# A change to a kernel

A Trainium2 kernel in raw Bass. Each change is traced through the code before it is run; then its result is given, and at the end why.

## The inputs

From the reference program:

~~~python
kernel_name = 'mk_xattn_ffn_d2_seqx_r4_b1fe95'
~~~

The reference program's inputs, by name, type and shape:

~~~text
x: float32 [4, 512, 256]
ctx_1024: float32 [4, 1024, 256]
mask_BxS2_bk0: bool [4, 1024]
L0_xattn_ln_x_g: float32 [256]
L0_xattn_ln_x_b: float32 [256]
L0_xattn_ln_l_g: float32 [256]
L0_xattn_ln_l_b: float32 [256]
L0_xattn_q_gamma: float32 [64]
L0_xattn_k_gamma: float32 [64]
L0_xattn_W_q: float32 [256, 256]
L0_xattn_W_kv: float32 [256, 512]
L0_xattn_W_out: float32 [256, 256]
L0_xattn_b_out: float32 [256]
L0_ffn_gate_w: float32 [16, 256]
L0_ffn_w_gate: float32 [16, 256, 128]
L0_ffn_w_up: float32 [16, 256, 128]
L0_ffn_w_down: float32 [16, 128, 256]
L0_ffn_ws_gate: float32 [256, 128]
L0_ffn_ws_up: float32 [256, 128]
L0_ffn_ws_down: float32 [128, 256]
L1_ffn_ln1_weight: float32 [256]
L1_ffn_ln1_bias: float32 [256]
L1_ffn_ln2_weight: float32 [256]
L1_ffn_ln2_bias: float32 [256]
L1_ffn_qkv_weight: float32 [384, 256]
L1_ffn_proj_weight: float32 [256, 256]
L1_ffn_router_weight: float32 [16, 256]
L1_ffn_moe_w1: float32 [16, 512, 256]
L1_ffn_moe_w2: float32 [16, 256, 512]
~~~

## The kernel

This version passes the check below. Parts that the changes do not touch are left out, as marked.

~~~python
from contextlib import ExitStack
import numpy as np
import concourse.bass as bass
from concourse import mybir
F32 = mybir.dt.float32
F32R = mybir.dt.float32r
F16 = mybir.dt.float16
I32 = mybir.dt.int32
U32 = mybir.dt.uint32
U8 = mybir.dt.uint8
ALU = mybir.AluOpType
ACT = mybir.ActivationFunctionType
AX = mybir.AxisListType
P = 128
B, S, D = 4, 512, 256
KC = D // P
TB = S // P
NT = B * TB
SC = 1024
CTB = SC // P
H0, DH0 = 4, 64
NPAIR = H0 // 2
KT0 = TB + CTB
NG = B * 3
E = 16
M0 = 128
F1 = 512
FC1 = F1 // P
NSLOT0 = (2 * NT * P + E * (P - 1)) // P
CAP1 = -(-(NT * P * 2 * 5) // (E * 4))
RT1 = -(-CAP1 // P)
NSLOT1 = E * RT1
H1, KV1, DH1 = 16, 4, 16
NRING = 6
NXG = 4
NYG = 4
RSQRT_SEED = float(0x5F3759DF)
BIG = 1e30
COLS = ("ln_x_g0", "ln_x_g1", "ln_x_b0", "ln_x_b1", "ln_l_g0", "ln_l_g1", "ln_l_b0", "ln_l_b1",
# ... lines 40 to 46 stand in the diff
def bc(ap, axis, n):
    a = ap.unsqueeze(axis)
    shape = list(a.shape)
    shape[axis] = n
    return a.broadcast_to(shape)
class BankRing:
    def __init__(self, banks, n, unit_done, evacuated):
        self.banks, self.n, self.unit_done, self.evac = banks, n, unit_done, evacuated
        self.unit = {}
    def take(self, pe, key):
        u = len(self.unit)
        self.unit[key] = u
        if u >= self.n:
            pe.wait_ge(self.evac[u % self.n], u // self.n)
        return self.bank(key)
    def bank(self, key):
        return self.banks[:, self.unit[key] % self.n, :]
    def done(self, key):
        return self.unit[key] + 1
    def evacuated(self, key):
        return self.evac[self.unit[key] % self.n]
    def wait_done(self, eng, key):
        eng.wait_ge(self.unit_done, self.done(key))
    def wait_evacuated(self, eng, key):
        eng.wait_ge(self.evacuated(key), self.unit[key] // self.n + 1)
def build(nc, a, out):
    ctx = ExitStack()
    with ctx:
        def sb(name, shape, dt=F32):
            return ctx.enter_context(nc.sbuf_tensor(name, shape, dt))
        def sem(name):
            return ctx.enter_context(nc.semaphore(name))
# ... lines 79 to 82 left out
        before = sb("before", [P, P], F16)
# ... lines 84 to 129 left out
        def place(at, name, shape, dt=F32):
            size = int(np.prod(shape[1:])) * {F16: 2, U8: 1}.get(dt, 4)
            t = nc.alloc_sbuf_tensor_at(name, shape, dt, offset=at[0])
            at[0] += -(-size // 32) * 32
            assert at[0] <= arena, (name, at[0], arena)
            return t
        at = [-(-base // 64) * 64]
# ... lines 137 to 141 left out
        qkv_w = place(at, "qkv_w", [P, KC, QKV])
# ... lines 143 to 172 left out
        at = [phase_at]
# ... lines 174 to 178 left out
        at = [ctx_at]
# ... lines 180 to 184 left out
        xg2 = place(at, "xg2", [P, NXG, D])
        assert at[0] <= work_at
        at = [work_at]
        un = place(at, "un", [P, B, D])
        uT = place(at, "uT", [P, KC, B * P])
        cprob = place(at, "cprob", [P, 2, SC])
        cprobT = place(at, "cprobT", [P, 2, SC])
        csum = place(at, "csum", [P, 3, 4])
        cmax = place(at, "cmax", [P, 2, 4])
        dn = place(at, "dn", [P, B, D])
        dT = place(at, "dT", [P, KC, B * P])
        hid = place(at, "hid", [P, 2, B, D])
        l_n = place(at, "l_n", [P, B, D])
        lT = place(at, "lT", [P, KC, B * P])
        qkv = place(at, "qkv", [P, B, QKV])
        prod = place(at, "prod", [P, B, D])
        at = [hT_at]
        att_s = place(at, "att_s", [P, B, H1, B])
        att_d = place(at, "att_d", [P, B, H1, B])
# ... lines 204 to 209 stand in the diff
        e_gu = place(at, "e_gu", [P, KC, E, 2 * M0])
        e_dn = place(at, "e_dn", [P, E, D])
        xg = place(at, "xg", [P, NXG, D])
        xgT = place(at, "xgT", [P, 3, D])
        silu = place(at, "silu", [P, 2, M0])
        up = place(at, "up", [P, 2, M0])
        mid = place(at, "mid", [P, 2, M0])
        midT = place(at, "midT", [P, 2, P])
        ysb = place(at, "ysb", [P, 3, D])
        ring_psum = ctx.enter_context(nc.psum_tensor("ring_psum", [P, NRING, 512], F32))
        acc_psum = ctx.enter_context(nc.psum_tensor("acc_psum", [P, 2, 512], F32))
        h_rows = nc.dram_tensor("h_rows", (NT * P, D), F32).ap()
        l_rows = nc.dram_tensor("l_rows", (NT * P, D), F32).ap()
        y2_rows = nc.dram_tensor("y2_rows", (E * CAP1, D), F32).ap()
        y_rows = nc.dram_tensor("y_rows", (NSLOT0 * P, D), F32).ap()
        x_loaded = [sem(f"x_loaded{b}") for b in range(B)]
        ctx_loaded = [sem(f"ctx_loaded{i}") for i in range(2)]
        small_loaded = sem("small_loaded")
        wa_loaded = sem("wa_loaded")
# ... lines 229 to 234 left out
        ln_applied = sem("ln_applied")
# ... lines 236 to 247 left out
        picks_ready = sem("picks_ready")
        rrow_ready = sem("rrow_ready")
        rowhot_ready = sem("rowhot_ready")
        out_stored = sem("out_stored")
        e_loaded = sem("e_loaded")
        shared_mid = sem("shared_mid")
        shared_added = sem("shared_added")
        tilehot_ready = sem("tilehot_ready")
        eslot_ready = sem("eslot_ready")
        slots_ready = sem("slots_ready")
        gathered = [sem(f"gathered{i}") for i in range(NXG)]
        silu_ready = sem("silu_ready")
        y_stored = [sem(f"y_stored{i}") for i in range(3)]
        y_gathered = [sem(f"y_gathered{i}") for i in range(NYG)]
        combined = sem("combined")
        ctx_n_loaded = sem("ctx_n_loaded")
        ctx_t_loaded = sem("ctx_t_loaded")
        wd_loaded = sem("wd_loaded")
        cmax_ready = sem("cmax_ready")
# ... lines 267 to 272 stand in the diff
        rl_diff = sem("rl_diff")
        rl_exp = sem("rl_exp")
        picks2_ready = sem("picks2_ready")
        hots2_ready = sem("hots2_ready")
        slots2_ready = sem("slots2_ready")
        gathered2 = [sem(f"gathered2_{i}") for i in range(NXG)]
        w_loaded = [sem(f"w_loaded{i}") for i in range(NW)]
        y2_stored = [sem(f"y2_stored{i}") for i in range(3)]
        y2_gathered = [sem(f"y2_gathered{i}") for i in range(NYG)]
        finished = sem("finished")
        ring = BankRing(ring_psum, NRING, unit_done, evacuated)
        def col(name):
            i = COLS.index(name)
            return cols[:, i:i + 1]
        def row(name):
            o, n = ROWS[name]
            return rows[:, o:o + n]
        ln_order = [0, 1]
        for b in range(B):
            ln_order.append(3 * b + 2)
            if b + 1 < B:
                ln_order.append(3 * b + 3)
            if b:
                ln_order.append(("h", b - 1))
            if b + 1 < B:
                ln_order.append(3 * b + 4)
        ln_order.append(("h", B - 1))
        ln_order.append(("c", 0))
        for i in range(NSTEP):
            if i % B == 2 and i // B + 1 < TB:
# ... lines 303 to 310 stand in the diff
        def tile_of(n):
            return n % B * TB + n // B
# ... lines 313 to 318 stand in the diff
            def transposes(g):
                pe.wait_ge(ln_applied, ln_at[g] + 1)
                for k in range(KC):
                    bank = ring.take(pe, ("xT", g, k))
                    for t in range(TB):
                        last = pe.transpose(bank[:, t * P:(t + 1) * P], xn[:, g % 2, t, k * P:(k + 1) * P], ident[:, :])
                    last.then_inc(unit_done, 1)
            def projections(g):
                project_keys(g)
                project_rows(g)
            def project_keys(g):
                for k in range(KC):
                    ring.wait_evacuated(pe, ("xT", g, k))
                for p in range(NPAIR):
                    bank = ring.take(pe, ("kT", g, p))
                    for k in range(KC):
                        last = pe.matmul(bank, wkv[:, k, p * P:(p + 1) * P], xnT[:, g % 2, k, :],
                                         start=(k == 0), stop=(k == KC - 1))
                    last.then_inc(unit_done, 1)
# ... lines 338 to 402 left out
            def expert_norm_transposes(b):
                pe.wait_ge(ln_applied, ln_at["h", b] + 1)
# ... lines 405 to 540 left out
            def turn_tokens(key, ln_key, src):
                pe.wait_ge(ln_applied, ln_at[ln_key] + 1)
                for k in range(KC):
                    bank = ring.take(pe, key + (k,))
                    for s in range(B):
                        last = pe.transpose(bank[:, s * P:(s + 1) * P], src[:, s, k * P:(k + 1) * P], ident[:, :])
                    last.then_inc(unit_done, 1)
            def context_scores(n):
# ... lines 549 to 552 left out
                for half in range(2):
                    bank = ring.take(pe, ("cs", n, half))
                    for k in range(KC):
                        last = pe.matmul(bank, uT[:, k, s * P:(s + 1) * P], ctx_t[:, k, s, half * 512:(half + 1) * 512],
                                         start=(k == 0), stop=(k == KC - 1))
                    last.then_inc(unit_done, 1)
            def context_turn(n):
                for half in range(2):
                    ring.wait_evacuated(pe, ("cs", n, half))
                for half in range(2):
                    bank = ring.take(pe, ("cp", n, half))
                    for t in range(4):
                        o = half * 512 + t * P
                        last = pe.transpose(bank[:, t * P:(t + 1) * P], cprob[:, n % 2, o:o + P], ident[:, :])
                    last.then_inc(unit_done, 1)
            def context_values(n):
                for half in range(2):
                    ring.wait_evacuated(pe, ("cp", n, half))
                bank = ring.take(pe, ("co", n))
                for t in range(CTB):
                    last = pe.matmul(bank[:, 0:D], cprobT[:, n % 2, t * P:(t + 1) * P], ctx_n[:, n % B, t, :],
                                     start=(t == 0), stop=(t == CTB - 1))
                last.then_inc(unit_done, 1)
            def project_qkv(c):
                for k in range(KC):
                    ring.wait_evacuated(pe, ("dT", c, k))
                for s in range(B):
                    bank = ring.take(pe, ("qkv", c, s))
                    for k in range(KC):
                        last = pe.matmul(bank[:, 0:QKV], dT[:, k, s * P:(s + 1) * P], qkv_w[:, k, :],
                                         start=(k == 0), stop=(k == KC - 1))
                    last.then_inc(unit_done, 1)
            def turn_attention(c):
                pe.wait_ge(att_done, c + 1)
                for k in range(KC):
                    bank = ring.take(pe, ("oT", c, k))
                    for s in range(B):
                        last = pe.transpose(bank[:, s * P:(s + 1) * P], att_o[:, s, k * P:(k + 1) * P], ident[:, :])
                    last.then_inc(unit_done, 1)
            def project_out(c):
                for k in range(KC):
                    ring.wait_evacuated(pe, ("oT", c, k))
                for i in range(2):
                    bank = ring.take(pe, ("po", c, i))
                    for t in range(2):
                        for k in range(KC):
                            last = pe.matmul(bank[:, t * D:(t + 1) * D], dT[:, k, (2 * i + t) * P:(2 * i + t + 1) * P],
                                             proj_w[:, k, :], start=(k == 0), stop=(k == KC - 1))
                    last.then_inc(unit_done, 1)
            def router2(c):
                for k in range(KC):
                    ring.wait_evacuated(pe, ("lT", c, k))
                bank = ring.take(pe, ("rt", c))
                for s in range(B):
                    for k in range(KC):
                        last = pe.matmul(bank[:, s * E:(s + 1) * E], lT[:, k, s * P:(s + 1) * P], router_w[:, k, :],
                                         start=(k == 0), stop=(k == KC - 1))
                last.then_inc(unit_done, 1)
            turn_tokens(("uT", 0), ("c", 0), un)
            pe.wait_ge(ctx_t_loaded, 16 * KC * B)
            pe.wait_ge(ctx_n_loaded, 16 * 2 * B)
            pe.wait_ge(wd_loaded, 48)
            for i in range(NSTEP):
                if i < NT:
                    context_scores(i)
                if 1 <= i <= NT:
                    context_turn(i - 1)
                if 2 <= i <= NT + 1:
# ... lines 621 to 638 stand in the diff
            pe.matmul(bank[:, 0:NT * E], ones16[:, :], earlier[:, 0:NT, :].rearrange("p t e -> p (t e)"),
                      start=False, stop=True).then_inc(unit_done, 1)
            pe.wait_ge(hots2_ready, 1)
            slot_sources(("source", 1), NSLOT1)
            def expert_turn(e):
                for k in range(KC):
                    bank = ring.take(pe, ("eT", e, k))
                    for r in range(RT1):
                        s, n = e * RT1 + r, min(P, CAP1 - r * P)
                        if k == 0:
                            pe.wait_ge(gathered2[s % NXG], 16 * (s // NXG + 1))
                        last = pe.transpose(bank[:, r * P:r * P + n], xg2[0:n, s % NXG, k * P:(k + 1) * P], ident[0:n, 0:n])
                    last.then_inc(unit_done, 1)
            def expert_up(e):
                for k in range(KC):
                    ring.wait_evacuated(pe, ("eT", e, k))
                pe.wait_ge(w_loaded[e % NW], 32 * (e // NW + 1))
                for f in range(FC1):
                    bank = ring.take(pe, ("h1", e, f))
# ... lines 658 to 678 left out
        def _(sp):
# ... lines 680 to 685 left out
            def load_ctx(c):
                if c >= 2:
                    g = (c - 2) // 2 * 3 + (c - 2) % 2 + 1
                    sp.wait_ge(ln_applied, ln_at[g] + 1)
                sp.dma_start(ctx_in[:, c % 2, :, :],
                             a["ctx"][c // 2, (c % 2) * S:(c % 2 + 1) * S, :].rearrange("(t p) d -> p t d", p=P)).then_inc(ctx_loaded[c % 2], 16)
            def store_normalized(b):
                sp.wait_ge(ln_applied, ln_at["h", b] + 1)
# ... lines 694 to 712 left out
            for s in range(NSLOT0):
# ... lines 714 to 718 left out
                elif s % 2 == 0 and s // 2 < KC * B + 2 * B:
                    b, half = divmod(s // 2 - KC * B, 2)
                    sp.dma_start(ctx_n[:, b, half * 4:half * 4 + 4, :],
                                 a["ctx"][b, half * 512:half * 512 + 512, :].rearrange("(t p) d -> p t d", p=P)).then_inc(ctx_n_loaded, 16)
            def load_expert(e):
                if e == 0:
                    ring.wait_done(sp, ("co", NT - 1))
# ... lines 726 to 729 left out
            for c in range(TB):
# ... lines 731 to 733 left out
                sp.wait_ge(ln_applied, ln_at["l", c] + 1)
                sp.dma_start(l_rows.rearrange("(s c p) d -> p s c d", s=B, c=TB)[:, :, c, :], l_n[:, :, :]).then_inc(l_stored, 16)
# ... lines 736 to 747 left out
        def _(pool):
            count = [0]
            def link(ins):
                count[0] += 1
                ins.then_inc(pool_step, 1)
                pool.wait_ge(pool_step, count[0])
# ... lines 754 to 771 left out
            def add_bias(b):
                pool.wait_ge(ln_applied, ln_at[3 * b] + 1)
                pool.wait_ge(small_loaded, 48)
                xs = x[:, TB * b:TB * b + TB, :]
                pool.tensor_tensor(xs, xs, bc(row("b_out"), 1, TB), ALU.add).then_inc(bias_added, 1)
            def queries_twice(b):
# ... lines 778 to 780 left out
                pool.tensor_tensor(qdup[:, :, 1, :], qn[:, :, :].rearrange("p t (h e) -> p (t h) e", h=H0),
                                   bc(rq[:, :], 2, DH0), ALU.mult).then_inc(qdup_ready, 1)
# ... lines 783 to 801 left out
                pool.tensor_tensor(mid[:, t % 2, :], silu[:, t % 2, :], up[:, t % 2, :], ALU.mult).then_inc(shared_mid, 1)
                if t >= 2:
                    add_shared(pool, t - 2)
            for t in (NT - 2, NT - 1):
                add_shared(pool, t)
            pool.wait_ge(slots_ready, 1)
            pool.wait_ge(hn_stored, 16 * B)
            for s in range(NSLOT0):
                if s >= NXG:
                    ring.wait_done(pool, ("xgT", s - NXG))
                pool.indirect_dma_start(xg[:, s % NXG, :], None, h_rows,
                                        bass.IndirectOffsetOnAxis(ap=source[:, s:s + 1], axis=0)).then_inc(gathered[s % NXG], 16)
            for i in range(3):
                pool.wait_ge(y_stored[i], 16 * len(range(i, NSLOT0, 3)))
            def gather_results(n):
                if n >= NYG:
                    pool.wait_ge(combined, n - NYG + 1)
                for k in range(2):
                    pool.indirect_dma_start(yg[:, n % NYG, k, :], None, y_rows,
# ... lines 821 to 828 stand in the diff
                if s >= NXG:
                    ring.wait_done(pool, ("eT", (s - NXG) // RT1, KC - 1))
                n = min(P, CAP1 - s % RT1 * P)
                pool.indirect_dma_start(xg2[0:n, s % NXG, :], None, l_rows,
                                        bass.IndirectOffsetOnAxis(ap=source[0:n, s:s + 1], axis=0)).then_inc(gathered2[s % NXG], 16)
            for i in range(3):
                pool.wait_ge(y2_stored[i], 16 * len(range(i, NSLOT1, 3)))
            for t in range(NT):
                if t >= NYG:
                    pool.wait_ge(finished, t - NYG + 1)
                else:
                    pool.wait_ge(combined, NT)
                for k in range(2):
                    pool.indirect_dma_start(yg[:, t % NYG, k, :], None, y2_rows,
                                            bass.IndirectOffsetOnAxis(ap=slot_u[:, t, k:k + 1], axis=0)).then_inc(y2_gathered[t % NYG], 16)
        @block.scalar
        def _(act):
            act.dma_start(wkv[:, :, :], a["wkv"]).then_inc(wa_loaded, 16)
            act.dma_start(wq[:, :, :], a["wq"]).then_inc(wa_loaded, 16)
# ... lines 848 to 869 left out
            def copies(key, dst):
                ring.wait_done(act, key)
                act.activation(dst, ring.bank(key), ACT.Copy).then_inc(ring.evacuated(key), 1)
            def copies_part(key, dst, n):
                ring.wait_done(act, key)
                act.activation(dst, ring.bank(key)[:, 0:n], ACT.Copy).then_inc(ring.evacuated(key), 1)
            def values(g):
# ... lines 877 to 879 left out
                for i in range(2):
                    copies(("v", g, i), vals[:, gg * TB + 2 * i:gg * TB + 2 * i + 2, :].rearrange("p t d -> p (t d)"))
            def queries(b):
                if b:
                    act.wait_ge(qdup_ready, 2 * b)
                for i in range(2):
                    copies(("q", 3 * b, i), qn[:, 2 * i:2 * i + 2, :].rearrange("p t d -> p (t d)"))
# ... lines 887 to 905 left out
            def expert_norm_turned(b):
                for k in range(KC):
                    copies(("hT", b, k), hT[:, k, b * S:(b + 1) * S])
# ... lines 909 to 972 left out
                    if s >= 3:
                        act.wait_ge(y_stored[s % 3], 16 * (s // 3))
                    if s == 0:
                        act.wait_ge(shared_added, NT)
                    copies_part(("y", s), ysb[:, s % 3, :], D)
            for k in range(KC):
                copies(("uT", 0, k), uT[:, k, :])
            for i in range(NSTEP):
                if i < NT:
                    if i >= 2:
                        ring.wait_done(act, ("cp", i - 2, 1))
                        if i >= 3:
                            act.wait_ge(x2_done, i - 2)
                    act.wait_ge(cmax_ready, i + 1)
                    for half in range(2):
                        key = ("cs", i, half)
                        act.activation(cprob[:, i % 2, half * 512:(half + 1) * 512], ring.bank(key), ACT.Exp,
                                       bias=cmax[:, i % 2, 3:4], scale=CSCALE,
                                       accum_out=csum[:, i % 3, half:half + 1]).then_inc(ring.evacuated(key), 1)
# ... lines 992 to 1003 stand in the diff
                        if c >= 2:
                            ring.wait_done(act, ("po", c - 2, 1))
                        ring.wait_done(act, key)
                        act.activation(dT[:, k, :], ring.bank(key), ACT.Identity, bias=col(f"ln1_b{k}"),
                                       scale=col(f"ln1_w{k}")).then_inc(ring.evacuated(key), 1)
                if phase == 3 and 0 <= c - 1 < TB:
                    if c >= 2:
                        act.wait_ge(att_done, c - 1)
                    for s in range(B):
# ... lines 1013 to 1029 stand in the diff
            def expert_turned(e):
                key = ("eT", e, 0)
                if e >= 2:
                    ring.wait_done(act, ("h1", e - 2, FC1 - 1))
                copies_part(key, eT[:, e % 2, 0, :], CAP1)
            expert_turned(0)
            for e in range(E):
                for j in range(FC1):
                    key = ("h1", e, j)
                    if e >= 2:
                        ring.wait_done(act, ("h2", e - 2, RT1 - 1))
                    ring.wait_done(act, key)
                    act.activation(h1[:, e % 2, j, :], ring.bank(key)[:, 0:CAP1], ACT.Gelu_apprx_tanh).then_inc(ring.evacuated(key), 1)
                if e + 1 < E:
                    expert_turned(e + 1)
        @block.vector
        def _(dve):
            count = [0]
            turn = [0]
            def link(ins):
                count[0] += 1
                ins.then_inc(dve_step, 1)
                dve.wait_ge(dve_step, count[0])
            def rsqrt(dst, var, n, scale, floor, add):
# ... lines 1054 to 1057 left out
                for i in range(3):
                    link(dve.tensor_tensor(t, y, y, ALU.mult))
                    link(dve.scalar_tensor_tensor(t, t, -0.5, v, ALU.mult, ALU.mult))
                    last = dve.scalar_tensor_tensor(dst if i == 2 else y, t, 1.5, y, ALU.add, ALU.mult)
# ... lines 1062 to 1064 left out
            def normalize(key):
                i = ln_at[key]
                if isinstance(key, tuple) and key[0] == "l":
                    src = hid[:, key[1] % 2, :, :]
# ... lines 1069 to 1099 left out
                if kind == "a":
                    if key >= 2:
                        ring.wait_done(dve, ("xT", key - 2, 1))
                    dst = xn[:, key % 2, :, :]
                elif kind == "h":
                    dst = hn[:, 0, :, :]
# ... lines 1106 to 1108 left out
                else:
                    c = key[1]
                    dst = {"c": un, "d": dn, "l": l_n}[kind]
                    if key == ("c", 0):
                        ring.wait_done(dve, ("y", NSLOT0 - 1))
                    if c:
                        ring.wait_done(dve, ({"c": "uT", "d": "dT", "l": "lT"}[kind], c - 1, KC - 1))
                        if kind == "l":
                            dve.wait_ge(l_stored, 16 * c)
                for t in range(TB):
                    if kind == "l":
                        dve.scalar_tensor_tensor(dst[:, t, :], src[:, t, :], mv[:, i % 4, t, 0:1], row("ln2_w"), ALU.subtract, ALU.mult)
                    else:
                        last = dve.tensor_scalar(dst[:, t, :], src[:, t, :], mv[:, i % 4, t, 0:1], rstd[:, i % 4, t:t + 1],
                                                 ALU.subtract, ALU.mult)
                if kind == "l":
                    turned = dve.tensor_copy(lnt[:, 0, :], lnt[:, 1, :])
                    link(turned)
                    for t in range(TB):
                        last = dve.scalar_tensor_tensor(dst[:, t, :], dst[:, t, :], rstd[:, i % 4, t:t + 1], row("ln2_b"),
                                                        ALU.mult, ALU.add)
                last.then_inc(ln_applied, 1)
# ... lines 1131 to 1153 left out
            def key_norms(g, n):
                b, gg = divmod(g, 3)
                ring.wait_evacuated(dve, ("ss", g + n - 1))
                dst = rkey[:, b % 2, gg * TB:(gg + n) * TB, :].rearrange("p t h -> p (t h)")
                src = kss[:, gg:gg + n, :].rearrange("p g h -> p (g h)")
                rsqrt(dst, src, n * TB * H0, 1.0 / DH0, 1e-16, False).then_inc(rkey_ready, n)
            def query_norms(b):
# ... lines 1161 to 1168 left out
                dve.tensor_tensor(qdup[:, :, 0, :], qn[:, :, :].rearrange("p t (h e) -> p (t h) e", h=H0),
                                  bc(rq[:, :], 2, DH0), ALU.mult).then_inc(qdup_ready, 1)
# ... lines 1171 to 1176 left out
            def add_probs(b, p, j):
# ... lines 1178 to 1186 left out
                dst = psums[:, m % 2, :]
                if j == 0:
                    dve.tensor_copy(dst, src).then_inc(psums_added, 1)
                else:
                    dve.tensor_tensor(dst, dst, src, ALU.add).then_inc(psums_added, 1)
# ... lines 1192 to 1210 left out
            def choose(b):
# ... lines 1212 to 1227 left out
                link(dve.scalar_tensor_tensor(weight[:, ts, :], top8[:, :, 0:2], 2.5, bc(wtmp[:, :, 1], 2, 2), ALU.mult, ALU.mult))
                pick_experts(b)
            def pick_experts(b):
                ts = slice(TB * b, TB * b + TB)
                for k in range(2):
                    last = dve.tensor_tensor(pick[:, k, ts, :], bc(iota[:, 0:E], 1, TB), bc(idxf[:, :, k], 2, E), ALU.is_equal)
# ... lines 1234 to 1240 left out
            def place_choices(b):
# ... lines 1242 to 1245 left out
                for k in range(2):
                    tmp = ptmp[:, k * TB:(k + 1) * TB, :]
                    ins = dve.tensor_tensor(tmp, pick[:, k, ts, :], counted, ALU.mult)
                    if k == 1 and b < B - 1:
                        ins.then_inc(ring.evacuated(key), 1)
                        ring.wait_evacuated(dve, key)
                    else:
                        link(ins)
# ... lines 1254 to 1317 left out
            def one_hots(dst, n, places):
                return dve.tensor_tensor(dst.rearrange("p t k j -> p (t k) j"), bc(iota16[:, 0:n], 1, 2 * NT),
                                         bc(places[:, :, :].rearrange("p t k -> p (t k)"), 2, n), ALU.is_equal)
            def tile_onehots(n):
                hot = tilehot[:, :, :, 0:n]
                link(one_hots(hot, n, rtile16))
                return dve.tensor_tensor(hot.rearrange("p t k j -> p (t k) j"), hot.rearrange("p t k j -> p (t k) j"),
                                         bc(token16[:, :, :].rearrange("p t k -> p (t k)"), 2, n), ALU.mult)
            link(dve.tensor_tensor(ecmp[:, 0:E, :], bc(etiles[:, 0, :], 2, E), bc(thresholds[:, :], 1, E), ALU.is_gt))
# ... lines 1327 to 1329 left out
            for k in range(2):
                link(dve.tensor_tensor(ptmp[:, :, :], pick[:, k, :, :], bc(etiles[:, 0, :], 1, NT), ALU.mult))
                link(dve.tensor_reduce(dest_f[:, :, k], ptmp[:, :, :], AX.X, ALU.add))
            link(dve.tensor_tensor(rtile[:, :, :], rtile[:, :, :], dest_f[:, :, :], ALU.add))
            ins = dve.tensor_scalar(dest_f[:, :, :], rtile[:, :, :], float(P), None, ALU.mult)
            link(ins)
# ... lines 1336 to 1343 left out
            link(dve.tensor_tensor(ecmp[:, 0:NSLOT0, :], bc(etiles[:, 2, :], 1, NSLOT0), bc(iota[:, 0:NSLOT0], 2, E), ALU.is_le))
# ... lines 1345 to 1352 left out
            def copy_out(key, dst, n):
                ring.wait_done(dve, key)
                dve.tensor_copy(dst, ring.bank(key)[:, 0:n]).then_inc(ring.evacuated(key), 1)
            for i in range(NSLOT0 + 3):
                if i < NSLOT0:
                    if i >= 3:
                        ring.wait_done(dve, ("gu", i - 3))
                    copy_out(("xgT", i), xgT[:, i % 3, :], D)
# ... lines 1361 to 1368 left out
                if 2 <= i <= NSLOT0 + 1:
# ... lines 1370 to 1372 left out
                    copy_out(("mT", s), midT[:, s % 2, :], P)
# ... lines 1374 to 1386 left out
            def context_max(n):
                if n >= 2:
                    for half in range(2):
                        ring.wait_evacuated(dve, ("cs", n - 2, half))
                for half in range(2):
                    ring.wait_done(dve, ("cs", n, half))
                    last = dve.tensor_reduce(cmax[:, n % 2, half:half + 1], ring.bank(("cs", n, half)), AX.X, ALU.max)
# ... lines 1394 to 1396 left out
            def add_context(n):
                t, key = tile_of(n), ("co", n)
# ... lines 1399 to 1402 left out
                                         ALU.mult, ALU.add).then_inc(ring.evacuated(key), 1)
                ring.wait_evacuated(dve, key)
                dve.tensor_copy(csum[:, n % 3, 2:3], csum[:, n % 3, 3:4]).then_inc(x2_done, 1)
            def attend_scores(c):
                for s in range(B):
                    ring.wait_evacuated(dve, ("qkv", c, s))
                if c:
                    dve.wait_ge(att_diff, c)
                for k in range(B):
                    n = B - k
                    q = qkv[:, k:B, 0:H1 * DH1].rearrange("p s (g r d) -> p s g r d", g=KV1, d=DH1)
                    key = bc(bc(qkv[:, k, H1 * DH1:(H1 + KV1) * DH1].rearrange("p (g d) -> p g d", d=DH1), 2, H1 // KV1), 1, n)
                    pr = prod[:, 0:n, :].rearrange("p s (g r d) -> p s g r d", g=KV1, d=DH1)
                    for s in range(n):
                        last = dve.tensor_tensor(pr[:, s], q[:, s], key[:, s], ALU.mult)
                    link(last)
                    last = dve.tensor_reduce(att_s[:, k:B, :, k], prod[:, 0:n, :].rearrange("p s (h d) -> p s h d", d=DH1), AX.X, ALU.add)
                    link(last)
                link(dve.tensor_reduce(att_m[:, 0, :, :], att_s[:, :, :, :], AX.X, ALU.max))
# ... lines 1422 to 1458 stand in the diff
                    ring.wait_done(dve, key)
                    xs = hid[:, c % 2, 2 * i:2 * i + 2, :]
                    dve.tensor_tensor(xs, ring.bank(key).rearrange("p (t d) -> p t d", t=2), xs, ALU.add).then_inc(ring.evacuated(key), 1)
                for i in range(2):
                    ring.wait_evacuated(dve, ("po", c, i))
            def router_diff(c):
                key = ("rt", c)
                ring.wait_done(dve, key)
                logits = ring.bank(key)[:, 0:B * E].rearrange("p (s e) -> p s e", e=E)
                link(dve.tensor_reduce(rm[:, 0, :], logits, AX.X, ALU.max))
                dve.tensor_tensor(rl[:, 0, :, :], logits, bc(rm[:, 0, :], 2, E), ALU.subtract).then_inc(ring.evacuated(key), 1)
                ring.wait_evacuated(dve, key)
                dve.tensor_copy(rm[:, 1, :], rm[:, 0, :]).then_inc(rl_diff, 1)
            def choose2(c):
                ts = slice(c, NT, TB)
                dve.wait_ge(rl_exp, c + 1)
                link(dve.tensor_reduce(rm[:, 0, :], rl[:, 1, :, :], AX.X, ALU.add))
                link(dve.reciprocal(rm[:, 1, :], rm[:, 0, :]))
                link(dve.tensor_tensor(score[:, :, :], rl[:, 1, :, :], bc(rm[:, 1, :], 2, E), ALU.mult))
                for s in range(B):
                    last = dve.max(top8[:, s, :], score[:, s, :])
                link(last)
                for s in range(B):
                    last = dve.max_index(idx8[:, s, :], top8[:, s, :], score[:, s, :])
                link(last)
                link(dve.tensor_copy(idxf[:, :, :], idx8[:, :, 0:2]))
                dve.tensor_copy(weight2[:, ts, :], top8[:, :, 0:2])
                for k in range(2):
                    last = dve.tensor_tensor(pick[:, k, ts, :], bc(iota[:, 0:E], 1, B), bc(idxf[:, :, k], 2, E), ALU.is_equal)
                link(last)
                link(dve.tensor_tensor(chosen[:, ts, :], pick[:, 0, ts, :], pick[:, 1, ts, :], ALU.add))
                counts = earlier[:, c + 1:NT + 1:TB, :]
                if c:
                    link(dve.tensor_tensor(counts, earlier[:, c:NT:TB, :], chosen[:, ts, :], ALU.add))
                else:
                    link(dve.tensor_copy(counts, chosen[:, ts, :]))
            for i in range(NSTEP):
# ... lines 1496 to 1507 stand in the diff
                    for n in range(B * (c + 1), B * (c + 2)):
                        combine(n)
                    dve.wait_ge(combined, B * (c + 2))
                    normalize(("c", c + 1))
                if phase == 1 and 0 <= c - 1 < TB:
                    normalize(("d", c - 1))
                    start_hidden(c - 1)
# ... lines 1515 to 1527 stand in the diff
                                        bc(earlier[:, b * TB, :], 1, TB), ALU.add)
                if b < B - 1:
                    link(ins)
            ins.then_inc(picks2_ready, 1)
            for k in range(2):
                link(dve.tensor_tensor(ptmp[:, :, :], pick[:, k, :, :], bc(iota[:, 0:E], 1, NT), ALU.mult))
                link(dve.tensor_reduce(dest_f[:, :, k], ptmp[:, :, :], AX.X, ALU.add))
            key = ("rank2", 0)
            ring.wait_done(dve, key)
            counted = ring.bank(key)[:, 0:NT * E].rearrange("p (t e) -> p t e", e=E)
            for k in range(2):
                link(dve.tensor_tensor(ptmp[:, :, :], pick[:, k, :, :], counted, ALU.mult))
                link(dve.tensor_reduce(rank[:, :, k], ptmp[:, :, :], AX.X, ALU.add))
            dve.tensor_copy(etiles[:, 1, :], ring.bank(key)[:, 0:E]).then_inc(ring.evacuated(key), 1)
            link(dve.tensor_scalar(keep[:, :, :], rank[:, :, :], float(CAP1), None, ALU.is_lt))
            link(dve.tensor_copy(rank_i[:, :, :], rank[:, :, :]))
            link(dve.tensor_scalar(part_i[:, :, :], rank_i[:, :, :], P - 1, None, ALU.bitwise_and))
            link(dve.tensor_copy(rrow16[:, :, :], part_i[:, :, :]))
            link(dve.tensor_scalar(part_i[:, :, :], rank_i[:, :, :], P.bit_length() - 1, None, ALU.arith_shift_right))
# ... lines 1547 to 1559 left out
            def expert_turned(e):
                if e >= 2:
                    ring.wait_done(dve, ("h1", e - 2, FC1 - 1))
                copy_out(("eT", e, 1), eT[:, e % 2, 1, :], CAP1)
# ... lines 1564 to 1574 left out
            dve.wait_ge(x3_done, TB)
# ... lines 1576 to 1625 left out
~~~

## The check

Each version is built for the chip and then run in the instruction-level simulator with its race detector on. The run must end, and the outputs must be finite and agree with the reference within bounds. A version can fail by a data race, a semaphore race, a deadlock, NaN or inf, wrong values, a read of memory that it has not written, or a refusal by the build. The simulator fills memory that was never written with NaN and refuses most reads of bytes that still belong to an earlier tile.

## Change 1, to the kernel above

~~~diff
--- before.py
+++ after.py
@@ -40,7 +40,7 @@
         "ln1_w0", "ln1_w1", "ln1_b0", "ln1_b1", "gamma_q", "gamma_k")
 ROWS = {"b_out": (0, D), "ln2_w": (D, D), "ln2_b": (2 * D, D), "gamma_q": (3 * D, DH0), "gamma_k": (3 * D + DH0, DH0)}
 NROW = 3 * D + 2 * DH0
-NSTEP = NT + 10
+NSTEP = NT + 11
 CSCALE = 0.25
 QKV = (H1 + 2 * KV1) * DH1
 NW = 4
@@ -204,6 +204,7 @@
         att_e = place(at, "att_e", [P, B, H1, B])
         att_m = place(at, "att_m", [P, 2, B, H1])
         att_o = place(at, "att_o", [P, B, D])
+        value_prod = place(at, "value_prod", [P, B - 1, D])
         rl = place(at, "rl", [P, 2, B, E])
         rm = place(at, "rm", [P, 2, B])
         at = [work_at]
@@ -267,6 +268,8 @@
         x2_done = sem("x2_done")
         att_diff = sem("att_diff")
         att_exp = sem("att_exp")
+        att_weights = sem("att_weights")
+        value_step = sem("value_step")
         att_done = sem("att_done")
         x3_done = sem("x3_done")
         l_stored = sem("l_stored")
@@ -303,8 +306,8 @@
                 ln_order.append(("c", i // B + 1))
             if i % B == 1 and 5 <= i < 5 + NT:
                 ln_order.append(("d", (i - 5) // B))
-            if i % B == 2 and 10 <= i:
-                ln_order.append(("l", (i - 10) // B))
+            if i % B == 3 and 11 <= i:
+                ln_order.append(("l", (i - 11) // B))
         ln_at = {k: i for i, k in enumerate(ln_order)}
         def step(b, p, j):
             return (b * NPAIR + p) * KT0 + j
@@ -313,6 +316,28 @@
         def add_shared(pool, t):
             ring.wait_evacuated(pool, ("sy", t))
             pool.tensor_tensor(x[:, t, :], x[:, t, :], ysb[:, t % 2, :], ALU.add).then_inc(shared_added, 1)
+        values_steps = [0]
+        def attend_values(eng, c):
+            def link(ins):
+                values_steps[0] += 1
+                ins.then_inc(value_step, 1)
+                eng.wait_ge(value_step, values_steps[0])
+            eng.wait_ge(att_weights, c + 1)
+            if c:
+                ring.wait_done(eng, ("oT", c - 1, KC - 1))
+            for k in range(B):
+                n = B - k
+                v = bc(qkv[:, k, (H1 + KV1) * DH1:QKV].rearrange("p (g d) -> p g d", d=DH1), 2, H1 // KV1)
+                dst = att_o if k == 0 else value_prod
+                for s in range(n):
+                    last = eng.tensor_tensor(dst[:, s, :].rearrange("p (g r d) -> p g r d", g=KV1, d=DH1), v,
+                                             bc(att_e[:, k + s, :, k].rearrange("p (g r) -> p g r", g=KV1), 3, DH1), ALU.mult)
+                link(last)
+                if k:
+                    last = eng.tensor_tensor(att_o[:, k:B, :], att_o[:, k:B, :], value_prod[:, 0:n, :], ALU.add)
+                    if k < B - 1:
+                        link(last)
+            last.then_inc(att_done, 1)
         block = ctx.enter_context(nc.Block())
         @block.tensor
         def _(pe):
@@ -621,18 +646,16 @@
                     context_values(i - 2)
                 if i % B == 3 and i // B + 1 < TB:
                     turn_tokens(("uT", i // B + 1), ("c", i // B + 1), un)
+                if i % B == 2 and 10 <= i:
+                    turn_attention((i - 10) // B)
+                    project_out((i - 10) // B)
                 if i % B == 2 and 6 <= i < 6 + NT:
                     turn_tokens(("dT", (i - 6) // B), ("d", (i - 6) // B), dn)
                 if i % B == 3 and 7 <= i < 7 + NT:
                     project_qkv((i - 7) // B)
-                if i % B == 1 and 9 <= i < 9 + NT:
-                    turn_attention((i - 9) // B)
-                if i % B == 1 and 9 <= i < 9 + NT:
-                    project_out((i - 9) // B)
-                if i % B == 3 and 11 <= i < 11 + NT:
-                    turn_tokens(("lT", (i - 11) // B), ("l", (i - 11) // B), l_n)
-                if i % B == 3 and 11 <= i < 11 + NT:
-                    router2((i - 11) // B)
+                if i % B == 0 and 12 <= i:
+                    turn_tokens(("lT", (i - 12) // B), ("l", (i - 12) // B), l_n)
+                    router2((i - 12) // B)
             pe.wait_ge(picks2_ready, 1)
             bank = ring.take(pe, ("rank2", 0))
             pe.matmul(bank[:, 0:NT * E], before[:, :], chosen[:, :, :].rearrange("p t e -> p (t e)"), start=True, stop=False)
@@ -821,8 +844,15 @@
                                             bass.IndirectOffsetOnAxis(ap=slot_u[:, tile_of(n), k:k + 1], axis=0)).then_inc(y_gathered[n % NYG], 16)
             for n in range(B):
                 gather_results(n)
+            def add_hidden(c):
+                pool.wait_ge(ln_applied, ln_at["l", c] + 1)
+                pool.tensor_tensor(x[:, c:NT:TB, :], x[:, c:NT:TB, :], hid[:, c % 2, :, :], ALU.add).then_inc(x3_done, 1)
             for n in range(B, NT):
                 gather_results(n)
+            for c in range(TB):
+                if c < TB - 1:
+                    attend_values(pool, c)
+                add_hidden(c)
             pool.wait_ge(slots2_ready, 1)
             pool.wait_ge(l_stored, 16 * TB)
             for s in range(NSLOT1):
@@ -992,12 +1022,16 @@
                 if 1 <= i <= NT:
                     if i >= 3:
                         ring.wait_done(act, ("co", i - 3))
-                    copies(("cp", i - 1, 0), cprobT[:, (i - 1) % 2, 0:512])
+                    for half in range(2):
+                        copies(("cp", i - 1, half), cprobT[:, (i - 1) % 2, half * 512:half * 512 + 512])
                 c, phase = divmod(i, B)
                 if phase == 3 and c + 1 < TB:
                     for k in range(KC):
                         ring.wait_done(act, ("cs", i, 1))
                         copies(("uT", c + 1, k), uT[:, k, :])
+                if phase == 2 and 0 <= c - 2 < TB:
+                    for k in range(KC):
+                        copies(("oT", c - 2, k), dT[:, k, :])
                 if phase == 2 and 0 <= c - 1 < TB:
                     for k in range(KC):
                         key = ("dT", c - 1, k)
@@ -1013,17 +1047,16 @@
                         copies_part(("qkv", c - 1, s), qkv[:, s, :], QKV)
                 if phase == 0 and 0 <= c - 2 < TB:
                     act.wait_ge(att_diff, c - 1)
+                    if c >= 3:
+                        act.wait_ge(att_done, c - 2)
                     act.activation(att_e[:, :, :, :].rearrange("p s h k -> p (s h k)"), att_d[:, :, :, :].rearrange("p s h k -> p (s h k)"),
                                    ACT.Exp, scale=DH1 ** -0.5).then_inc(att_exp, 1)
-                if phase == 1 and 0 <= c - 2 < TB:
+                if phase == 0 and 0 <= c - 3 < TB:
                     for k in range(KC):
-                        copies(("oT", c - 2, k), dT[:, k, :])
-                if phase == 3 and 0 <= c - 2 < TB:
-                    for k in range(KC):
-                        if c >= 3:
-                            ring.wait_done(act, ("rt", c - 3))
-                        copies(("lT", c - 2, k), lT[:, k, :])
-                if phase == 0 and 0 <= c - 3 < TB:
+                        if c >= 4:
+                            ring.wait_done(act, ("rt", c - 4))
+                        copies(("lT", c - 3, k), lT[:, k, :])
+                if phase == 1 and 0 <= c - 3 < TB:
                     act.wait_ge(rl_diff, c - 2)
                     act.activation(rl[:, 1, :, :].rearrange("p s e -> p (s e)"), rl[:, 0, :, :].rearrange("p s e -> p (s e)"),
                                    ACT.Exp).then_inc(rl_exp, 1)
@@ -1422,37 +1455,19 @@
                 if c:
                     dve.wait_ge(att_exp, c)
                 dve.tensor_tensor(att_d[:, :, :, :], att_s[:, :, :, :], bc(att_m[:, 0, :, :], 3, B), ALU.subtract).then_inc(att_diff, 1)
-            def attend_values(c):
+            def attend_weights(c):
                 dve.wait_ge(att_exp, c + 1)
                 link(dve.tensor_reduce(att_m[:, 1, :, :], att_e[:, :, :, :], AX.X, ALU.add))
                 link(dve.reciprocal(att_m[:, 1, :, :], att_m[:, 1, :, :]))
-                link(dve.tensor_tensor(att_e[:, :, :, :], att_e[:, :, :, :], bc(att_m[:, 1, :, :], 3, B), ALU.mult))
-                if c:
-                    ring.wait_done(dve, ("oT", c - 1, KC - 1))
-                for k in range(B):
-                    n = B - k
-                    v = bc(qkv[:, k, (H1 + KV1) * DH1:QKV].rearrange("p (g d) -> p g d", d=DH1), 2, H1 // KV1)
-                    dst = att_o if k == 0 else prod
-                    for s in range(n):
-                        last = dve.tensor_tensor(dst[:, s, :].rearrange("p (g r d) -> p g r d", g=KV1, d=DH1), v,
-                                                 bc(att_e[:, k + s, :, k].rearrange("p (g r) -> p g r", g=KV1), 3, DH1), ALU.mult)
-                    link(last)
-                    if k:
-                        last = dve.tensor_tensor(att_o[:, k:B, :], att_o[:, k:B, :], prod[:, 0:n, :], ALU.add)
-                        if k < B - 1:
-                            link(last)
-                last.then_inc(att_done, 1)
+                dve.tensor_tensor(att_e[:, :, :, :], att_e[:, :, :, :], bc(att_m[:, 1, :, :], 3, B), ALU.mult).then_inc(att_weights, 1)
             def start_hidden(c):
                 i = ln_at["d", c]
                 if c >= 2:
-                    dve.wait_ge(ln_applied, ln_at["l", c - 2] + 1)
+                    dve.wait_ge(x3_done, c - 1)
                 for s in range(B):
                     last = dve.tensor_scalar(hid[:, c % 2, s, :], x[:, c + s * TB, :], mv[:, i % 4, s, 0:1], hid_rstd[:, s:s + 1],
                                              ALU.subtract, ALU.mult)
                 link(last)
-            def add_hidden(c):
-                dve.wait_ge(ln_applied, ln_at["d", c] + 1)
-                dve.tensor_tensor(x[:, c:NT:TB, :], x[:, c:NT:TB, :], hid[:, c % 2, :, :], ALU.add).then_inc(x3_done, 1)
             def add_projection(c):
                 for i in range(2):
                     key = ("po", c, i)
@@ -1496,12 +1511,8 @@
                 c, phase = divmod(i, B)
                 if i < NT:
                     context_max(i)
-                if phase == 2 and 0 <= c - 2 < TB:
+                if phase == 3 and 0 <= c - 2 < TB:
                     add_projection(c - 2)
-                if 1 <= i <= NT:
-                    if i >= 3:
-                        ring.wait_done(dve, ("co", i - 3))
-                    copy_out(("cp", i - 1, 1), cprobT[:, (i - 1) % 2, 512:1024], 512)
                 if 2 <= i <= NT + 1:
                     add_context(i - 2)
                 if phase == 2 and c + 1 < TB:
@@ -1515,13 +1526,14 @@
                 if phase == 3 and 0 <= c - 1 < TB:
                     attend_scores(c - 1)
                 if phase == 0 and 0 <= c - 2 < TB:
-                    attend_values(c - 2)
-                if phase == 2 and 0 <= c - 2 < TB:
+                    attend_weights(c - 2)
+                    if c - 2 == TB - 1:
+                        attend_values(dve, c - 2)
+                if phase == 3 and 0 <= c - 2 < TB:
                     normalize(("l", c - 2))
-                if phase == 3 and 0 <= c - 2 < TB:
-                    router_diff(c - 2)
-                    add_hidden(c - 2)
                 if phase == 0 and 0 <= c - 3 < TB:
+                    router_diff(c - 3)
+                if phase == 1 and 0 <= c - 3 < TB:
                     choose2(c - 3)
             for b in range(1, B):
                 ins = dve.tensor_tensor(earlier[:, b * TB + 1:(b + 1) * TB + 1, :], earlier[:, b * TB + 1:(b + 1) * TB + 1, :],
~~~

### Trace

1. Hunks in order.
- `NSTEP` goes from NT + 10 to NT + 11. With B = 4, TB = 4, NT = 16, that is 26 to 27.
- New SBUF tile `value_prod` [P, 3, 256].
- New semaphores `att_weights` and `value_step`.
- `ln_order`: the "l" keys move to i % 4 == 3, 11 <= i.
- `attend_values(eng, c)` becomes shared code over qkv, att_e, att_o, value_prod, value_step and att_done.
- PE: attention turn and out-projection move to i % 4 == 2, `10 <= i`, ahead of the dT turn. The lT turn and router move to i % 4 == 0, `12 <= i`.
- Pool: `add_hidden` for all c and `attend_values` for c = 0..2.
- ACT: both cp halves; oT at phase 2, lT at phase 0, router exp at phase 1; a new att_done wait before att_e.
- DVE: `attend_weights`; `start_hidden` waits on x3_done; the cp copy and `add_hidden` are removed; `attend_values(dve, 3)`; shifted phases.

2. Space and placement of `value_prod`: 3 * 256 * 4 = 3072 bytes. At `hT_at`, the printed tiles are att_s, att_d and att_e at 1024 each, att_m 512, att_o 4096, value_prod 3072, rl 512 and rm 32, about 11.3 KB. hT is indexed up to column B*S = 2048, so one k plane alone is 8 KB and the two planes are 16 KB. The growth stays inside that. Bytes are written first: `dst = att_o if k == 0 else value_prod` is written for s < n and then `value_prod[:, 0:n, :]` is read, with n at most 3. Closed.

3. Pool legality. All operands of `eng.tensor_tensor` in `attend_values` are SBUF tiles, so the Trainium skill's PSUM ban on GpSimd does not bite. Each core reads its own partitions only, so the cross-core staleness case does not arise. Each product is followed by `link(last)` before the add, and each add with k < 3 is linked before value_prod is rewritten. The last add (k = 3) is not linked. Can the next c overwrite value_prod under it? `ring.wait_done(eng, ("oT", c - 1, KC - 1))` needs PE to have passed `att_done` >= c, which that add increments. Closed.

4. `value_step` across two engines. Each c makes links at k=0 (1), k=1 (2), k=2 (2), k=3 (1), six in total. Pool reaches 18 over c = 0..2 and DVE starts at 19. The body for gpsimd is traced before that for vector, so the counter continues. Could Pool increments meet a DVE wait? DVE c = 3 waits for oT(2), which needs att_done >= 3, after Pool's 18 linked steps. Ordered. att_done's fourth increment is likewise after the third.

5. att_e and qkv reuse. ACT writes att_e for cc = c - 2 after `act.wait_ge(att_done, c - 2)` when c >= 3, so values(cc - 1) is finished. The qkv copy for cc = c - 1 waits `att_done` >= cc. DVE's scaling of att_e increments att_weights, and values waits c + 1. att_m is not read by Pool. Closed.

6. dT shared by dT and oT. At ACT i = 10: oT(0) is copied, then dT(1) waits `("po", 0, 1)`. PE at i = 10 issues oT, po, then dT(1), so the order agrees. The oT(0) copy overwrites dT(0), which qkv(0) has read, since att_done 1 descends from qkv(0). Closed.

7. Ring and cross-engine cycles in a middle trip, numbering units from i = 10: cs 0,1; cp 2,3; co 4; oT 5,6; po 7,8; dT 9,10; i = 11: cs 11,12; cp 13,14; co 15; uT 16,17; qkv 18-21; i = 12: cs 22,23; cp 24,25; co 26; lT 27,28; rt 29. cp10's first half (13) waits for po (7), evacuated by DVE's `add_projection` at i = 11, after `context_max(11)`, which needs units 11 and 12; those wait for oT 5 and 6 from ACT. Unit 35 (cs14) waits for rt 29, evacuated by `router_diff(0)` at DVE i = 12. No cycle.

8. Does Pool arrive late? `gather_results(15)` waits combined >= 12, met by DVE at i = 6. Then values(0) needs att_weights 1 at DVE i = 8, and PE wants att_done 1 at i = 10. `add_hidden(0)` waits for l0 at DVE i = 11 before values(1), whose result PE wants at i = 14. `start_hidden(2)` at DVE i = 13 waits x3_done >= 1, which comes from `add_hidden(0)`. It also protects hid[0], read by that add. `start_hidden(3)` at i = 17 waits for 2, with l1 at i = 15. Closed.

9. ln counts. ln_order takes "l" at i = 11, 15, 19, 23, and DVE normalises it at phase 3, c - 2 = 0..3, the same steps. i = 27 is outside. c and d keys are unchanged. Consistent.

10. Last trips of the PE loop. `for i in range(NSTEP)` now runs i = 0..26. The lT/router guard `i % B == 0 and 12 <= i` gives 12, 16, 20, 24, hence c = 0..3. The attention guard is `if i % B == 2 and 10 <= i:` with no upper bound. Its hits are 10, 14, 18, 22 and also 26, since 26 % 4 = 2. Then (26 - 10) // 4 = 4, so `turn_attention(4)` is issued although TB = 4.

11. What does it wait on? `pe.wait_ge(att_done, c + 1)` is att_done >= 5. Incrementers: Pool's `if c < TB - 1: attend_values(pool, c)` gives three, and DVE's `if c - 2 == TB - 1` gives one. `last.then_inc(att_done, 1)` is once per call, so the maximum is 4. Does another engine add a c = 4? ACT and DVE test `0 <= c - 2 < TB`; at i = 26, c = 6, c - 2 = 4 fails the test. So att_done stays at 4 and PE stops.

12. Does the build stop earlier on this? ("oT", 4, k) and ("po", 4, i) are simply new dictionary keys, the dT and att_o indices do not depend on c, and proj_w is fixed. Nothing is out of range. The four extra units would also never be evacuated. Downstream, DVE reaches `ring.wait_done(dve, ("rank2", 0))` and cannot pass, since PE never issues rank2; Pool waits on slots2_ready. Every engine blocks.

13. Other moves. rl[:, 0] is rewritten by `router_diff(1)` at DVE i = 16, after choose2(0) at i = 13 waited for rl_exp. l_n reuse still waits for lT(c-1). cprobT's upper half, now on ACT, keeps the `("co", i - 3)` wait. No race is seen.

14. Weighing: the re-homed work traces cleanly through i = 25. The fault is certain on every schedule: the new NSTEP admits i = 26 and the lower-only guard issues a fifth attention turn that waits for att_done 5 out of 4. The forecast is a hang on the tensor engine.

Verdict before the run: it deadlocks (chance of passing: 3 in 100).

### Result

The version deadlocked.

~~~text
DeadlockException: Deadlock detected!
simulate(): machine quiescent with 28 timeline(s) still parked — deadlock:
  core 0 I-11995: parked on SemWait { wait: SyncWait { sync_type: semaphore, id: 112, ant_name: Some("unit_done"), wait_mode: sem_ge_imm, wait_value: Some(714), wait_reg: None }, receive_overhead_ns: 7 }
  core 0 I-4597: parked on SemWait { wait: SyncWait { sync_type: semaphore, id: 164, ant_name: Some("att_done"), wait_mode: sem_ge_imm, wait_value: Some(5), wait_reg: None }, receive_overhead_ns: 12 }
  core 0 I-5545: parked on SemWait { wait: SyncWait { sync_type: semaphore, id: 116, ant_name: Some("evacuated3"), wait_mode: sem_ge_imm, wait_value: Some(121), wait_reg: None }, receive_overhead_ns: 0 }
[cut]
~~~

## Trying a fix

Steps 10 and 11 found this fault: the parked wait on `att_done` for 5 is `turn_attention(4)` at i = 26, while only four increments exist. The `unit_done` wait for 714 is likely a downstream wait. The attention guard needs its upper bound back; the other open guards stay within range.

~~~diff
--- before.py
+++ after.py
@@ -647,5 +647,5 @@
                 if i % B == 3 and i // B + 1 < TB:
                     turn_tokens(("uT", i // B + 1), ("c", i // B + 1), un)
-                if i % B == 2 and 10 <= i:
+                if i % B == 2 and 10 <= i < 10 + NT:
                     turn_attention((i - 10) // B)
                     project_out((i - 10) // B)
~~~

With 10 + NT = 26 the guard admits 10, 14, 18 and 22 only, so four turns meet four `att_done` increments and the four units that nobody evacuates disappear. The tensor engine then goes on to `rank2`. Space and semaphores are unchanged, and the ring keys after the loop simply move four units earlier. The remaining risk is a fault behind the hang, such as an ordering gap in the work moved to Pool; steps 5 and 8 hold there. Chance of passing: 90 in 100.

The patched version passed the check.

The pass confirms that the added bound cures the hang and that the moved work runs through to the end in the simulator; the patched version was not run on a chip. The patch adds no order and gives up nothing of the change. Setting `NSTEP` back to NT + 10 would also drop the extra step, since the last one with work is i = 25; no run tested that. The reading of the `unit_done` wait as downstream rests partly on left-out lines.

## Why change 1 failed

The rule comes from the code: a wait for at least a count above the total of all increments never passes. Before the change, `9 <= i < 9 + NT` shut out i = 25, the last step of that loop.

A chip would hang too, since nothing else raises `att_done`; the Trainium skill's page "Debugging Trainium Hangs" lists an unsatisfiable semaphore wait as a usual cause (not run).

The trace in hindsight. The forecast of a hang was right, and steps 10 and 11 decided it. The patched version, whose new bound removes only the hit at i = 26, bears them out. Step 2 sized hT from its index range and an assumed 4-byte type, since its declaration is left out, and step 7 followed only a few trips of the ring. The patched version keeps the Pool split, `value_prod` and the moved phases, so its pass settles the doubts about space, ring order, `value_step` and buffer reuse for the check. The trace named no second fault, and none showed.

To carry over. When a software-pipelined loop gains steps or a stage moves to another phase, list every hit of each guard up to the last index, and compare each wait's value there with the total number of increments.
